# A change to a kernel

A Trainium2 kernel in raw Bass. Each change is traced through the code before it is run; then its result is given, and at the end why.

## The inputs

From the reference program:

~~~python
kernel_name = 'mk_prb_d1_jaxref_r8_6bd542'
~~~

The reference program's inputs, by name, type and shape:

~~~text
L0_attn_x: float32 [8, 512, 128]
L0_attn_delta: float32 [128, 2, 1]
L0_attn_alpha: float32 [128, 2, 1]
L0_attn_beta: float32 [128, 2, 1]
L0_attn_gamma: float32 [128, 2]
L0_attn_omega: float32 [128]
L0_ffn_Wg: float32 [4, 128, 4]
L0_ffn_bg: float32 [4, 4]
L0_ffn_W1: float32 [4, 128, 512]
L0_ffn_b1: float32 [4, 512]
L0_ffn_W2: float32 [4, 512, 128]
L0_ffn_b2: float32 [4, 128]
~~~

## The kernel

This version passes the check below.

~~~python
from contextlib import ExitStack
import concourse.bass as bass
from concourse import mybir
F32 = mybir.dt.float32
F32R = mybir.dt.float32r
I32 = mybir.dt.int32
ALU = mybir.AluOpType
ACT = mybir.ActivationFunctionType
AX_X = mybir.AxisListType.X
def ema_and_routed_ffn_kernel(nc, x, delta, alpha, beta, gamma, omega, Wg, bg, W1, b1, W2, b2, out):
    B, T, H = x.shape
    R, _, E = Wg.shape
    F = W1.shape[2]
    N = delta.shape[1]
    P = 128
    FC = F // P
    STEPS = E * FC
    TILES = T // P
    NTILES = B * TILES
    PAIRS = B // 2
    SLOTS = B * R
    LAG = 3
    ZR = 4
    YR = 2
    TR = 4
    CH = B * T // (SLOTS // 2)
    HALVES = T // CH
    LN_EPS = 1e-05
    RSQRT_MAGIC = 0x5F3759DF
    NEWTON = 3
    EARLY = 2
    PER_SLOT = 2
    INTAKE_SLOTS = (B - EARLY) * TILES // PER_SLOT
    EMA_SCALE = (1.0 / N) ** 0.5
    ROWS = E * FC + E + 1
    assert INTAKE_SLOTS % 2 == 0 and EARLY == 2
    assert H == P and T == 512 and SLOTS % 2 == 0 and HALVES == 2 and STEPS == 16
    HI_ON_DVE = (4,12,15)
    GATE_T_AT = 13
    TANH_AT = 12
    HI_ON_ACT = [j for j in range(STEPS) if j not in HI_ON_DVE]
    x_v = x.rearrange("b (t p) h -> b p t h", p=P)
    out_v = out.rearrange("b (t p) h -> b p t h", p=P)
    with ExitStack() as ctx:
        def sb(name, shape, dt=F32):
            return ctx.enter_context(nc.sbuf_tensor(name, shape, dt))
        def sem(name):
            return ctx.enter_context(nc.semaphore(name))
        x_tok = sb("x_tok", [P, NTILES, H])
        xn_early = sb("xn_early", [P, EARLY, TILES, H])
        xn_pair = sb("xn_pair", [P, PER_SLOT, H])
        xn_T = sb("xn_T", [P, B * T])
        state = sb("state", [P, B * T])
        attn_T = sb("attn_T", [P, B * T])
        w1_raw = sb("w1_raw", [P, E, F])
        w2_raw = sb("w2_raw", [P, E, FC, H])
        w1_hi = sb("w1_hi", [P, E, F], F32R)
        w1_lo = sb("w1_lo", [P, E, F], F32R)
        w2_hi = sb("w2_hi", [P, E, FC, H], F32R)
        w2_lo = sb("w2_lo", [P, E, FC, H], F32R)
        wg_raw = sb("wg_raw", [P, R, E])
        wg_split = sb("wg_split", [P, R, 2, E], F32R)
        bg_bc = sb("bg_bc", [P, R, E])
        rows = sb("rows", [ROWS, P])
        cols = sb("cols", [P, ROWS])
        cur_hi = sb("cur_hi", [P, 2, T], F32R)
        cur_lo = sb("cur_lo", [P, 2, T], F32R)
        h_hi = sb("h_hi", [P, ZR, T], F32R)
        h_lo = sb("h_lo", [P, ZR, T], F32R)
        lg = sb("lg", [P, TILES, E])
        top1 = sb("top1", [P, TILES])
        beats = sb("beats", [P, TILES, E, E])
        ties = sb("ties", [P, TILES, E, E])
        rank = sb("rank", [P, TILES, E])
        half_sel = sb("half_sel", [P, TILES, E])
        below = sb("below", [P, TILES, E])
        below_sel = sb("below_sel", [P, TILES, E])
        gap = sb("gap", [P, TILES])
        gate_arg = sb("gate_arg", [P, TILES, E])
        gate_tanh = sb("gate_tanh", [P, TILES, E])
        gate_w = sb("gate_w", [P, E, TILES])
        gate_T = sb("gate_T", [E * TILES, P])
        gate_rows = nc.dram_tensor("gate_rows", [E, T], F32, kind="Internal").ap()
        gate_bc = sb("gate_bc", [P, 2, E, T])
        weighted = sb("weighted", [P, TR, T])
        ident = sb("ident", [P, P])
        lower = sb("lower", [P, E, E])
        bn = sb("bn", [P, NTILES, 6])
        mv = sb("mv", [P, NTILES, 2])
        var_eps = sb("var_eps", [P, NTILES])
        half_bits = sb("half_bits", [P, NTILES], I32)
        newton = sb("newton", [P, NTILES])
        rstd = sb("rstd", [P, NTILES])
        ema_in = sb("ema_in", [P, 4, N])
        ema_e = sb("ema_e", [P, 2, N])
        ema_s = sb("ema_s", [P, 2, N])
        ema_pa = sb("ema_pa", [P, N])
        ema_q = sb("ema_q", [P, N])
        ema_c = sb("ema_c", [P, 3, N])
        omega_half = sb("omega_half", [P, 1])
        q_tab = sb("q_tab", [P, N, T])
        zeros = sb("zeros", [P, T])
        ema = sb("ema", [P, N, 1 + CH])
        pre = sb("pre", [P, CH])
        pre_tanh = sb("pre_tanh", [P, CH])
        warm = sb("warm", [P, 1])
        z = ctx.enter_context(nc.psum_tensor("z", [P, ZR, T], F32))
        y = ctx.enter_context(nc.psum_tensor("y", [P, YR, T], F32))
        misc = ctx.enter_context(nc.psum_tensor("misc", [P, 2, T], F32))
        b1_col = cols[:, 0:E * FC]
        b2_col = cols[:, E * FC:E * FC + E]
        omega_col = cols[:, E * FC + E:ROWS]
        x_in = [sem(f"x_in{b}") for b in range(EARLY + 1)]
        w1_in = [sem(f"w1_in{e}") for e in range(E)]
        w2_in = [sem(f"w2_in{e}") for e in range(E)]
        rows_in = sem("rows_in")
        gate_in = sem("gate_in")
        ema_coef_in = sem("ema_coef_in")
        out_done = sem("out_done")
        consts = sem("consts")
        stats = sem("stats")
        rstd_step = sem("rstd_step")
        xn_ready = sem("xn_ready")
        intake_xn = sem("intake_xn")
        intake_psum = sem("intake_psum")
        intake_T = sem("intake_T")
        intake_state = sem("intake_state")
        xnT_psum = sem("xnT_psum")
        xnT_ready = sem("xnT_ready")
        state_ready = sem("state_ready")
        cols_psum = sem("cols_psum")
        cols_ready = sem("cols_ready")
        w_hi = sem("w_hi")
        w_lo = sem("w_lo")
        wg_ready = sem("wg_ready")
        ema_exp = sem("ema_exp")
        ema_chain = sem("ema_chain")
        q_ready = sem("q_ready")
        z_full = sem("z_full")
        gelu_done = sem("gelu_done")
        hi_act = sem("hi_act")
        hi_dve = sem("hi_dve")
        lo_done = sem("lo_done")
        y_full = sem("y_full")
        combined = sem("combined")
        added = sem("added")
        cur_hi_ready = sem("cur_hi_ready")
        cur_ready = sem("cur_ready")
        lg_psum = sem("lg_psum")
        gate_step = sem("gate_step")
        gap_done = sem("gap_done")
        tanh_done = sem("tanh_done")
        gate_ready = sem("gate_ready")
        gateT_psum = sem("gateT_psum")
        gateT_ready = sem("gateT_ready")
        rows_out = sem("rows_out")
        bc_in = [sem(f"bc_in{e}") for e in range(E)]
        ema_step = sem("ema_step")
        pre_tanh_done = sem("pre_tanh_done")
        final_T = sem("final_T")
        final_psum = sem("final_psum")
        final_ready = sem("final_ready")
        GATE_STEPS = 12
        EMA_STEPS = 7
        def wait(eng, s, value):
            if not isinstance(value, int) or value > 0:
                eng.wait_ge(s, value)
        def block_of(k, parity):
            turn = (k - parity) // 2
            return 2 * (turn // R) + parity, turn % R
        def tokens(b, size=T):
            return bass.ds(b * size, size)
        def intake_tokens(k):
            return bass.ds((EARLY * TILES + PER_SLOT * (k - 1)) * P, PER_SLOT * P)
        def run_slots(eng, slot):
            slot(0, 0, first=True)
            with eng.Fori(0, INTAKE_SLOTS // 2) as i:
                slot(2 * i + 1, 1, intake=True)
                slot(2 * i + 2, 0, intake=True)
            with eng.Fori(INTAKE_SLOTS // 2, SLOTS // 2 - 1) as i:
                slot(2 * i + 1, 1)
                slot(2 * i + 2, 0)
            slot(SLOTS - 1, 1, last=True)
        block = ctx.enter_context(nc.Block())
        @block.sync
        def _(sp):
            def load_x(b):
                sp.dma_start(x_tok[:, b * TILES:(b + 1) * TILES, :], x_v[b]).then_inc(x_in[b], 16)
            def load_w2(e):
                sp.dma_start(w2_raw[:, e], W2[e].rearrange("(c p) h -> p c h", p=P)).then_inc(w2_in[e], 16)
            load_x(0)
            load_w2(0)
            load_x(1)
            for e in range(1, E):
                sp.dma_start(w1_raw[:, e], W1[e]).then_inc(w1_in[e], 16)
                load_w2(e)
            sp.dma_start(x_tok[:, EARLY * TILES:NTILES, :].rearrange("p (b t) h -> p b t h", t=TILES),
                         x[EARLY:B].rearrange("b (t p) h -> p b t h", p=P)).then_inc(x_in[EARLY], 16)
            count_regs = [sp.alloc_register(f"count{n}") for n in range(4)]
            def broadcast_gate(k, parity):
                counts = (k + 1, 16 * k, E * (k - 1), 16 * (k + 1))
                if not isinstance(k, int):
                    for register, count in zip(count_regs, counts):
                        sp.reg_mov(register, count)
                    counts = [sp.snap(register) for register in count_regs]
                transposed, last_in, used, in_dram = counts
                sp.wait_ge(gateT_ready, transposed)
                if not isinstance(k, int) or k > 0:
                    for e in range(E):
                        sp.wait_ge(bc_in[e], last_in)
                sp.dma_start(gate_rows.rearrange("e (t p) -> (e t) p", p=P), gate_T[:]).then_inc(rows_out, 16)
                if not isinstance(k, int) or k > 1:
                    sp.wait_ge(combined, used)
                sp.wait_ge(rows_out, in_dram)
                for e in range(E):
                    sp.dma_start(gate_bc[:, parity, e, :],
                                 gate_rows[e].partition_broadcast(P)).then_inc(bc_in[e], 16)
            broadcast_gate(0, 0)
            broadcast_gate(1, 1)
            with sp.Fori(1, SLOTS // 2) as i:
                broadcast_gate(2 * i, 0)
                broadcast_gate(2 * i + 1, 1)
            for b in range(B):
                sp.wait_ge(final_ready, b + 1)
                sp.dma_start(out_v[b], x_tok[:, b * TILES:(b + 1) * TILES, :]).then_inc(out_done, 16)
            sp.wait_ge(out_done, 16 * B)
        @block.gpsimd
        def _(pool):
            start_reg = pool.alloc_register("start_reg")
            pool.memset(ident[:], 0.0).then_inc(consts, 1)
            pool.wait_ge(consts, 1)
            pool.affine_select(out=ident[:], in_=ident[:], compare_op=ALU.not_equal, fill=1.0, base=0,
                               pattern=[[-1, P]], channel_multiplier=1).then_inc(consts, 1)
            pool.memset(lower[:], 0.0).then_inc(consts, 1)
            pool.wait_ge(consts, 3)
            pool.affine_select(out=lower[:], in_=lower[:], compare_op=ALU.is_ge, fill=1.0, base=0,
                               pattern=[[-1, E], [1, E]], channel_multiplier=0).then_inc(consts, 1)
            pool.memset(zeros[:], 0.0).then_inc(consts, 1)
            def tokens_after_wait(b):
                if isinstance(b, int):
                    return tokens(b)
                pool.reg_mov(start_reg, b * T)
                return bass.ds(pool.snap(start_reg, min_val=0, max_val=(B - 1) * T), T)
            def split_state(k, b, parity):
                pool.wait_ge(cur_hi_ready, k + 1)
                at = tokens_after_wait(b)
                pool.tensor_tensor(cur_lo[:, parity, :], state[:, at],
                                   cur_hi[:, parity, :].bitcast(F32), ALU.subtract).then_inc(cur_ready, 1)
            for e in range(E):
                pool.wait_ge(w_hi, 2 * e + 1)
                pool.tensor_tensor(w1_lo[:, e], w1_raw[:, e], w1_hi[:, e].bitcast(F32),
                                   ALU.subtract).then_inc(w_lo, 1)
                pool.wait_ge(w_hi, 2 * e + 2)
                pool.tensor_tensor(w2_lo[:, e], w2_raw[:, e], w2_hi[:, e].bitcast(F32),
                                   ALU.subtract).then_inc(w_lo, 1)
            def scan_multiplier():
                pool.wait_ge(consts, 5)
                pool.wait_ge(q_ready, 1)
                for n in range(N):
                    pool.tensor_scalar(q_tab[:, n, :], zeros[:], ema_q[:, n:n + 1], None, ALU.add).then_inc(consts, 1)
                pool.wait_ge(consts, 5 + N)
                pool.memset(q_tab[:, :, 0:1], 0.0).then_inc(q_ready, 1)
            def slot(k, parity, first=False, last=False, intake=False):
                b, _ = block_of(k, parity)
                if not first:
                    prev, _ = block_of(k - 1, 1 - parity)
                    pool.wait_ge(combined, E * k)
                    pool.wait_ge(added, E * k - 1)
                    at = tokens_after_wait(prev)
                    pool.tensor_tensor(state[:, at], state[:, at], weighted[:, E - 1, :],
                                       ALU.add).then_inc(added, 1)
                if not last:
                    nxt, _ = block_of(k + 1, 1 - parity)
                    split_state(k + 1, nxt, 1 - parity)
                if first:
                    scan_multiplier()
                for e in range(E - 1):
                    if e == 2 and intake:
                        pool.wait_ge(intake_T, k)
                        pool.reg_mov(start_reg, (EARLY * TILES + PER_SLOT * (k - 1)) * P)
                        at = bass.ds(pool.snap(start_reg, min_val=0, max_val=(B * T - PER_SLOT * P)), PER_SLOT * P)
                        pool.tensor_copy(state[:, at], xn_T[:, at]).then_inc(intake_state, 1)
                    if last and e >= 1:
                        pool.wait_ge(ema_step, EMA_STEPS * HALVES * (B - 1) + 1)
                        for f in range(0, B // 2) if e == 1 else range(B // 2, B - 1):
                            pool.wait_ge(added, E * k)
                            pool.tensor_tensor(state[:, tokens(f)], state[:, tokens(f)], attn_T[:, tokens(f)],
                                               ALU.add).then_inc(final_T, 1)
                    pool.wait_ge(combined, E * k + e + 1)
                    wait(pool, added, E * k + e)
                    at = tokens_after_wait(b)
                    pool.tensor_tensor(state[:, at], state[:, at], weighted[:, e, :],
                                       ALU.add).then_inc(added, 1)
            run_slots(pool, slot)
            pool.wait_ge(ema_step, EMA_STEPS * (SLOTS // 2) + 1)
            pool.wait_ge(added, E * SLOTS - 1)
            pool.tensor_tensor(state[:, tokens(B - 1)], state[:, tokens(B - 1)], attn_T[:, tokens(B - 1)],
                               ALU.add).then_inc(added, 1)
        @block.scalar
        def _(act):
            act.dma_start(w1_raw[:, 0], W1[0]).then_inc(w1_in[0], 16)
            act.dma_start(rows[0:E * FC, :], b1.rearrange("e (c p) -> (e c) p", p=P)).then_inc(rows_in, 16)
            act.dma_start(rows[E * FC:E * FC + E, :], b2).then_inc(rows_in, 16)
            act.dma_start(rows[E * FC + E:ROWS, :], omega.rearrange("(o p) -> o p", o=1)).then_inc(rows_in, 16)
            act.dma_start(wg_raw[:], Wg.rearrange("r h e -> h r e")).then_inc(gate_in, 16)
            act.dma_start(bg_bc[:].rearrange("p r e -> p (r e)"),
                          bg.rearrange("r e -> (r e)").partition_broadcast(P)).then_inc(gate_in, 16)
            for b, v in enumerate((delta, alpha, beta)):
                act.dma_start(ema_in[:, b, :], v.rearrange("d n o -> d (n o)")).then_inc(ema_coef_in, 16)
            act.dma_start(ema_in[:, 3, :], gamma).then_inc(ema_coef_in, 16)
            def split_weights_hi(e):
                act.wait_ge(w1_in[e], 16)
                nc.scalar.copy(w1_hi[:, e], w1_raw[:, e]).then_inc(w_hi, 1)
                act.wait_ge(w2_in[e], 16)
                nc.scalar.copy(w2_hi[:, e], w2_raw[:, e]).then_inc(w_hi, 1)
            def early_T(b):
                act.wait_ge(xnT_psum, b + 1)
                if b == 0:
                    act.wait_ge(cur_ready, 1)
                nc.scalar.copy(xn_T[:, tokens(b)], y[:, b, :]).then_inc(xnT_ready, 1)
                nc.scalar.copy(state[:, tokens(b)], y[:, b, :]).then_inc(state_ready, 1)
            split_weights_hi(0)
            act.wait_ge(cols_psum, 1)
            nc.scalar.copy(cols[:], misc[:, 0, 0:ROWS]).then_inc(cols_ready, 1)
            split_weights_hi(1)
            early_T(0)
            early_T(1)
            act.wait_ge(ema_coef_in, 16 * 4)
            nc.scalar.activation(ema_e[:], ema_in[:, 0:2, :], ACT.Exp, scale=-1.0).then_inc(ema_exp, 1)
            nc.scalar.activation(warm[:], ident[:, 0:1], ACT.Gelu_apprx_tanh)
            def gate_tanh_of(k):
                act.wait_ge(gate_step, GATE_STEPS * (k + 1))
                nc.scalar.activation(gate_tanh[:], gate_arg[:], ACT.Tanh).then_inc(tanh_done, 1)
            gate_tanh_of(0)
            def slot(k, parity, first=False, last=False, intake=False):
                for j in range(STEPS):
                    act.wait_ge(z_full, STEPS * k + j + 1)
                    nc.scalar.activation(z[:, j % ZR, :], z[:, j % ZR, :], ACT.Gelu_apprx_tanh,
                                         bias=b1_col[:, j:j + 1]).then_inc(gelu_done, 1)
                    if j == 11 and parity == 1:
                        c = (k - 1) // 2
                        act.wait_ge(ema_step, EMA_STEPS * (c + 1))
                        nc.scalar.activation(pre_tanh[:], pre[:], ACT.Tanh).then_inc(pre_tanh_done, 1)
                    if j == TANH_AT and not last:
                        gate_tanh_of(k + 1)
                    if j in HI_ON_ACT:
                        act.wait_ge(gelu_done, STEPS * k + j + 1)
                        nc.scalar.copy(h_hi[:, j % ZR, :], z[:, j % ZR, :]).then_inc(hi_act, 1)
                    if first and j in (1, 5):
                        split_weights_hi(2 + j // 4)
            act.wait_ge(cols_ready, 1)
            run_slots(act, slot)
        @block.vector
        def _(dve):
            def ln_stats(b):
                t0 = b * TILES
                def sums():
                    dve.wait_ge(x_in[min(b, EARLY)], 16)
                    for t in range(t0, t0 + TILES):
                        ins = dve.bn_stats(bn[:, t, :], x_tok[:, t, :])
                    ins.then_inc(stats, 1)
                def moments():
                    dve.wait_ge(stats, 3 * b + 1)
                    for t in range(t0, t0 + TILES):
                        ins = dve.bn_aggr(mv[:, t, :], bn[:, t, :])
                    ins.then_inc(stats, 1)
                    dve.wait_ge(stats, 3 * b + 2)
                    dve.tensor_scalar(var_eps[:, t0:t0 + TILES], mv[:, t0:t0 + TILES, 1], LN_EPS, None,
                                      ALU.add).then_inc(stats, 1)
                return [sums, moments]
            def ln_rsqrt(b0, b1, n0):
                at = slice(b0 * TILES, b1 * TILES)
                def guess():
                    dve.wait_ge(stats, 3 * b1)
                    dve.tensor_scalar(half_bits[:, at], var_eps[:, at].bitcast(I32), 1, None,
                                      ALU.logical_shift_right).then_inc(rstd_step, 1)
                    dve.wait_ge(rstd_step, n0 + 1)
                    dve.tensor_scalar(rstd[:, at].bitcast(I32), half_bits[:, at], -1.0, float(RSQRT_MAGIC),
                                      ALU.mult, ALU.add).then_inc(rstd_step, 1)
                def newton_step(i):
                    def op():
                        n = n0 + 2 + 3 * i
                        dve.wait_ge(rstd_step, n)
                        dve.scalar_tensor_tensor(out=newton[:, at], in0=rstd[:, at], scalar=-0.5, in1=rstd[:, at],
                                                 op0=ALU.mult, op1=ALU.mult).then_inc(rstd_step, 1)
                        dve.wait_ge(rstd_step, n + 1)
                        dve.tensor_tensor(newton[:, at], newton[:, at], var_eps[:, at],
                                          ALU.mult).then_inc(rstd_step, 1)
                        dve.wait_ge(rstd_step, n + 2)
                        dve.scalar_tensor_tensor(out=rstd[:, at], in0=newton[:, at], scalar=1.5, in1=rstd[:, at],
                                                 op0=ALU.add, op1=ALU.mult).then_inc(rstd_step, 1)
                    return op
                return [guess] + [newton_step(i) for i in range(NEWTON)]
            RSQRT_STEPS = 2 + 3 * NEWTON
            def ln_apply(b):
                dve.wait_ge(rstd_step, RSQRT_STEPS * (b + 1))
                for t in range(TILES):
                    n = b * TILES + t
                    ins = dve.tensor_scalar(xn_early[:, b, t, :], x_tok[:, n, :], mv[:, n, 0:1],
                                            rstd[:, n:n + 1], ALU.subtract, ALU.mult)
                ins.then_inc(xn_ready, 1)
            for b in range(EARLY):
                for op in ln_stats(b) + ln_rsqrt(b, b + 1, RSQRT_STEPS * b):
                    op()
                ln_apply(b)
                if b == 0:
                    dve.wait_ge(xnT_psum, 1)
                    dve.tensor_copy(cur_hi[:, 0, :], y[:, 0, :]).then_inc(cur_hi_ready, 1)
                    dve.wait_ge(cur_hi_ready, 1)
                    dve.tensor_tensor(cur_lo[:, 0, :], y[:, 0, :], cur_hi[:, 0, :].bitcast(F32),
                                      ALU.subtract).then_inc(cur_ready, 1)
            dve.wait_ge(gate_in, 32)
            dve.tensor_copy(wg_split[:, :, 0, :], wg_raw[:]).then_inc(wg_ready, 1)
            dve.wait_ge(wg_ready, 1)
            dve.tensor_tensor(wg_split[:, :, 1, :], wg_raw[:], wg_split[:, :, 0, :].bitcast(F32),
                              ALU.subtract).then_inc(wg_ready, 1)
            def ema_coefficients():
                dve.wait_ge(ema_exp, 1)
                dve.tensor_scalar(ema_s[:], ema_e[:], 1.0, None, ALU.add).then_inc(ema_chain, 1)
                dve.wait_ge(ema_chain, 1)
                dve.reciprocal(ema_e[:], ema_s[:]).then_inc(ema_chain, 1)
                dve.wait_ge(ema_chain, 2)
                dve.tensor_tensor(ema_pa[:], ema_e[:, 0, :], ema_e[:, 1, :], ALU.mult).then_inc(ema_chain, 1)
                dve.wait_ge(ema_chain, 3)
                dve.tensor_scalar(ema_q[:], ema_pa[:], -1.0, 1.0, ALU.mult, ALU.add).then_inc(q_ready, 1)
                dve.tensor_tensor(ema_c[:, 0, :], ema_e[:, 0, :], ema_in[:, 2, :], ALU.mult).then_inc(ema_chain, 1)
                dve.tensor_scalar(ema_c[:, 1, :], ema_in[:, 3, :], EMA_SCALE, 0.5, ALU.mult,
                                  ALU.mult).then_inc(ema_chain, 1)
                dve.wait_ge(ema_chain, 5)
                dve.tensor_tensor(ema_c[:, 2, :], ema_c[:, 0, :], ema_c[:, 1, :], ALU.mult).then_inc(ema_chain, 1)
                dve.wait_ge(cols_ready, 1)
                dve.tensor_scalar(omega_half[:], omega_col, 0.5, None, ALU.mult).then_inc(ema_chain, 1)
            def gate_ops(k, rnd):
                g0 = GATE_STEPS * k
                def logits_a():
                    dve.wait_ge(lg_psum, k + 1)
                    bias = bg_bc[:, bass.ds(rnd, 1), :].broadcast_to([P, TILES, E])
                    dve.tensor_tensor(lg[:], lg_ps[:, :, 0, :], bias, ALU.add).then_inc(gate_step, 1)
                def logits_b():
                    dve.wait_ge(gate_step, g0 + 1)
                    dve.tensor_tensor(lg[:], lg_ps[:, :, 1, :], lg[:], ALU.add).then_inc(gate_step, 1)
                def top():
                    dve.wait_ge(gate_step, g0 + 2)
                    dve.tensor_reduce(top1[:], lg[:], AX_X, ALU.max).then_inc(gate_step, 1)
                def rank_beats():
                    other = lg[:].unsqueeze(2).broadcast_to([P, TILES, E, E])
                    mine = lg[:].unsqueeze(3).broadcast_to([P, TILES, E, E])
                    dve.tensor_tensor(beats[:], other, mine, ALU.is_gt).then_inc(gate_step, 1)
                def rank_ties():
                    other = lg[:].unsqueeze(2).broadcast_to([P, TILES, E, E])
                    mine = lg[:].unsqueeze(3).broadcast_to([P, TILES, E, E])
                    dve.tensor_tensor(ties[:], other, mine, ALU.is_equal).then_inc(gate_step, 1)
                def rank_low_ties():
                    dve.wait_ge(gate_step, g0 + 5)
                    dve.tensor_tensor(ties[:], ties[:], lower[:].unsqueeze(1).broadcast_to([P, TILES, E, E]),
                                      ALU.mult).then_inc(gate_step, 1)
                def rank_all():
                    dve.wait_ge(gate_step, g0 + 6)
                    dve.tensor_tensor(beats[:], beats[:], ties[:], ALU.add).then_inc(gate_step, 1)
                def ranks():
                    dve.wait_ge(gate_step, g0 + 7)
                    dve.tensor_reduce(rank[:], beats[:], AX_X, ALU.add).then_inc(gate_step, 1)
                def distance():
                    dve.tensor_tensor(below[:], lg[:], top1[:].unsqueeze(2).broadcast_to([P, TILES, E]),
                                      ALU.subtract).then_inc(gate_step, 1)
                def selected():
                    dve.wait_ge(gate_step, g0 + 8)
                    dve.tensor_scalar(half_sel[:], rank[:], 2.0, 0.5, ALU.is_lt, ALU.mult).then_inc(gate_step, 1)
                def selected_distance():
                    dve.wait_ge(gate_step, g0 + 10)
                    dve.tensor_tensor(below_sel[:], below[:], half_sel[:], ALU.mult).then_inc(gate_step, 1)
                def distance_of_two():
                    dve.wait_ge(gate_step, g0 + 11)
                    dve.tensor_reduce(gap[:], below_sel[:], AX_X, ALU.add).then_inc(gap_done, 1)
                def softmax_arg():
                    dve.wait_ge(gap_done, k + 1)
                    dve.tensor_tensor(gate_arg[:], below[:], gap[:].unsqueeze(2).broadcast_to([P, TILES, E]),
                                      ALU.subtract).then_inc(gate_step, 1)
                return [[logits_a, logits_b], [top, rank_beats, rank_ties], [rank_low_ties, rank_all],
                        [ranks, distance, selected], [selected_distance, distance_of_two, softmax_arg]]
            def gate_weights(k):
                dve.wait_ge(tanh_done, k + 1)
                dve.scalar_tensor_tensor(out=gate_w[:].rearrange("p e t -> p t e"), in0=gate_tanh[:], scalar=1.0,
                                         in1=half_sel[:], op0=ALU.add, op1=ALU.mult).then_inc(gate_ready, 1)
            def gate_T_copy(k):
                dve.wait_ge(gateT_psum, k + 1)
                wait(dve, rows_out, 16 * k)
                dve.tensor_copy(gate_T[:], misc[0:E * TILES, 0, 0:P]).then_inc(gateT_ready, 1)
            lg_ps = misc[:, 1, 0:TILES * 2 * E].rearrange("p (t s e) -> p t s e", t=TILES, s=2)
            for ops in gate_ops(0, 0):
                for op in ops:
                    op()
            gate_weights(0)
            gate_T_copy(0)
            def split_state_hi(k, b, parity):
                dve.tensor_copy(cur_hi[:, parity, :], state[:, tokens(b)]).then_inc(cur_hi_ready, 1)
            def combine(k, e, parity):
                dve.wait_ge(y_full, E * k + e + 1)
                dve.wait_ge(bc_in[e], 16 * (k + 1))
                if e < E - 1 or isinstance(k, int):
                    wait(dve, added, E * k + e + 1 - TR)
                dve.scalar_tensor_tensor(out=weighted[:, e, :], in0=y[:, e % YR, :], scalar=b2_col[:, e:e + 1],
                                         in1=gate_bc[:, parity, e, :], op0=ALU.add,
                                         op1=ALU.mult).then_inc(combined, 1)
            dve.memset(ema[:, :, 0:1], 0.0).then_inc(ema_step, 1)
            def attention(c):
                s0 = EMA_STEPS * c + 1
                chunk = tokens(c, CH)
                half = tokens(c % HALVES, CH)
                def scan(n):
                    def op():
                        dve.wait_ge(q_ready, 2)
                        dve.wait_ge(ema_step, s0)
                        dve.tensor_tensor_scan(ema[:, n, 1:1 + CH], q_tab[:, n, half], xn_T[:, chunk],
                                               ema[:, n, 0:1], ALU.mult, ALU.add).then_inc(ema_step, 1)
                    return op
                def residual():
                    dve.tensor_scalar(pre[:], xn_T[:, chunk], omega_half[:], None, ALU.mult).then_inc(ema_step, 1)
                def carry():
                    dve.wait_ge(ema_step, s0 + 2)
                    dve.tensor_copy(ema[:, :, 0:1], ema[:, :, CH:CH + 1]).then_inc(ema_step, 1)
                def mix(n):
                    def op():
                        dve.wait_ge(ema_step, s0 + 4 + n)
                        dve.scalar_tensor_tensor(out=pre[:], in0=ema[:, n, 1:1 + CH], scalar=ema_c[:, 2, n:n + 1],
                                                 in1=pre[:], op0=ALU.mult, op1=ALU.add).then_inc(ema_step, 1)
                    return op
                def silu():
                    dve.wait_ge(pre_tanh_done, c + 1)
                    dve.scalar_tensor_tensor(out=attn_T[:, chunk], in0=pre_tanh[:], scalar=1.0, in1=pre[:],
                                             op0=ALU.add, op1=ALU.mult).then_inc(ema_step, 1)
                return [[scan(0)], [scan(1)], [residual, carry], [mix(0)], [mix(1)], [silu]]
            def slot(k, parity, first=False, last=False, intake=False):
                extra = {}
                if first:
                    for b in range(EARLY, B):
                        extra.setdefault(2 * b - 3, []).append(ln_stats(b)[0])
                        extra.setdefault(2 * b - 2, []).append(ln_stats(b)[1])
                    guess, *newton_steps = ln_rsqrt(EARLY, B, RSQRT_STEPS * EARLY)
                    extra.setdefault(13, []).append(guess)
                    extra[14] = newton_steps[:1]
                    extra[15] = newton_steps[1:]
                    extra[0] = [ema_coefficients]
                if last:
                    for b in range(B - 1):
                        extra.setdefault(min(10 + b, 15), []).append(lambda b=b: final_add(b))
                if not last:
                    nxt, rnd = block_of(k + 1, 1 - parity)
                    def next_state():
                        if first:
                            dve.wait_ge(state_ready, 2)
                        else:
                            dve.wait_ge(added, E * k)
                            dve.wait_ge(z_full, STEPS * k)
                        split_state_hi(k + 1, nxt, 1 - parity)
                    extra.setdefault(3, []).append(next_state)
                    for n, ops in enumerate(gate_ops(k + 1, rnd)):
                        extra.setdefault(6 + n, []).extend(ops)
                    extra.setdefault(13, []).append(lambda: gate_weights(k + 1))
                    extra.setdefault(15, []).append(lambda: gate_T_copy(k + 1))
                if intake:
                    tile = EARLY * TILES + PER_SLOT * (k - 1)
                    def intake_apply():
                        if parity == 1:
                            dve.wait_ge(rstd_step, RSQRT_STEPS * (EARLY + 1))
                        for t in range(PER_SLOT):
                            ins = dve.tensor_scalar(xn_pair[:, t, :], x_tok[:, bass.ds(tile + t, 1), :],
                                                    mv[:, bass.ds(tile + t, 1), 0], rstd[:, bass.ds(tile + t, 1)],
                                                    ALU.subtract, ALU.mult)
                        ins.then_inc(intake_xn, 1)
                    def intake_copy():
                        dve.wait_ge(intake_psum, k)
                        dve.tensor_scalar(xn_T[:, intake_tokens(k)], misc[:, 1, 0:PER_SLOT * P], 1.0, None,
                                          ALU.mult).then_inc(intake_T, 1)
                    extra.setdefault(4, []).append(intake_apply)
                    extra.setdefault(11, []).append(intake_copy)
                if parity == 1:
                    for j, ops in zip((0, 2, 3, 5, 8, 14), attention((k - 1) // 2)):
                        extra.setdefault(j, []).extend(ops)
                for j in range(STEPS):
                    if j in HI_ON_DVE:
                        dve.wait_ge(gelu_done, STEPS * k + j + 1)
                        dve.tensor_copy(h_hi[:, j % ZR, :], z[:, j % ZR, :]).then_inc(hi_dve, 1)
                        n = HI_ON_DVE.index(j)
                        dve.wait_ge(hi_dve, len(HI_ON_DVE) * k + n + 1)
                    else:
                        dve.wait_ge(hi_act, len(HI_ON_ACT) * k + HI_ON_ACT.index(j) + 1)
                    dve.tensor_tensor(h_lo[:, j % ZR, :], z[:, j % ZR, :], h_hi[:, j % ZR, :].bitcast(F32),
                                      ALU.subtract).then_inc(lo_done, 1)
                    if j == 1 and not first:
                        combine(k - 1, E - 1, 1 - parity)
                    if j % FC == 2 and j > FC:
                        combine(k, j // FC - 1, parity)
                    for op in extra.get(j, []):
                        op()
            def final_add(b):
                dve.wait_ge(final_psum, b + 1)
                xs = x_tok[:, b * TILES:(b + 1) * TILES, :].rearrange("p t h -> p (t h)")
                src = misc[:, b % 2, :] if b < B - 1 else z[:, 0, :]
                dve.tensor_tensor(xs, src, xs, ALU.add).then_inc(final_ready, 1)
            run_slots(dve, slot)
            combine(SLOTS - 1, E - 1, 1)
            dve.wait_ge(combined, E * SLOTS)
            dve.wait_ge(added, E * SLOTS)
            dve.tensor_tensor(state[:, tokens(B - 1)], state[:, tokens(B - 1)], weighted[:, E - 1, :],
                              ALU.add).then_inc(final_T, 1)
            final_add(B - 1)
        @block.tensor
        def _(pe):
            pe.wait_ge(consts, 2)
            pe.wait_ge(rows_in, 48)
            pe.transpose(misc[:, 0, 0:ROWS], rows[:], ident[0:ROWS, 0:ROWS]).then_inc(cols_psum, 1)
            def early_transpose(b):
                pe.wait_ge(xn_ready, b + 1)
                for t in range(TILES):
                    ins = pe.transpose(y[:, b, t * P:(t + 1) * P], xn_early[:, b, t, :], ident[:])
                ins.then_inc(xnT_psum, 1)
            def intake_transpose(k):
                pe.wait_ge(intake_xn, k)
                pe.wait_ge(gate_step, GATE_STEPS * (k + 1) + 2)
                for t in range(PER_SLOT):
                    ins = pe.transpose(misc[:, 1, t * P:(t + 1) * P], xn_pair[:, t, :], ident[:])
                ins.then_inc(intake_psum, 1)
            def final_transpose(b):
                pe.wait_ge(final_T, b + 1)
                if 2 <= b < B - 1:
                    pe.wait_ge(final_ready, b - 1)
                dst = misc[:, b % 2, :] if b < B - 1 else z[:, 0, :]
                for t in range(TILES):
                    ins = pe.transpose(dst[:, t * P:(t + 1) * P],
                                       state[:, b * T + t * P:b * T + (t + 1) * P], ident[:])
                ins.then_inc(final_psum, 1)
            def logits(k, rnd, parity):
                pe.wait_ge(cur_ready, k + 1)
                if isinstance(k, int) and k == 0:
                    pe.wait_ge(wg_ready, 2)
                for t in range(TILES):
                    w = wg_split[:, bass.ds(rnd, 1), :, :].rearrange("p r s e -> p (r s e)")
                    dst = misc[:, 1, t * 2 * E:(t + 1) * 2 * E]
                    pe.matmul(dst, cur_hi[:, parity, t * P:(t + 1) * P], w, start=True, stop=False)
                    ins = pe.matmul(dst, cur_lo[:, parity, t * P:(t + 1) * P], w, start=False, stop=True)
                ins.then_inc(lg_psum, 1)
            def gate_transpose(k):
                pe.wait_ge(gate_ready, k + 1)
                if isinstance(k, int) and k == 0:
                    pe.wait_ge(cols_ready, 1)
                else:
                    pe.wait_ge(gateT_ready, k)
                pe.transpose(misc[0:E * TILES, 0, 0:P], gate_w[:].rearrange("p e t -> p (e t)"),
                             ident[:]).then_inc(gateT_psum, 1)
            def up(j, parity):
                e, c = divmod(j, FC)
                hi, lo = (w[:, e, c * P:(c + 1) * P] for w in (w1_hi, w1_lo))
                dst = z[:, j % ZR, :]
                pe.matmul(dst, hi, cur_hi[:, parity, :], start=True, stop=False)
                pe.matmul(dst, hi, cur_lo[:, parity, :], start=False, stop=False)
                pe.matmul(dst, lo, cur_hi[:, parity, :], start=False, stop=True).then_inc(z_full, 1)
            def down(k, j):
                e, c = divmod(j, FC)
                pe.wait_ge(lo_done, STEPS * k + j + 1)
                if c == 0:
                    wait(pe, combined, E * k + e + 1 - YR)
                hi, lo = (w[:, e, c, :] for w in (w2_hi, w2_lo))
                dst = y[:, e % YR, :]
                pe.matmul(dst, hi, h_hi[:, j % ZR, :], start=(c == 0), stop=False)
                pe.matmul(dst, hi, h_lo[:, j % ZR, :], start=False, stop=False)
                ins = pe.matmul(dst, lo, h_hi[:, j % ZR, :], start=False, stop=(c == FC - 1))
                if c == FC - 1:
                    ins.then_inc(y_full, 1)
            early_transpose(0)
            pe.wait_ge(cur_ready, 1)
            pe.wait_ge(w_lo, 1)
            for j in range(LAG):
                up(j, 0)
            early_transpose(1)
            logits(0, 0, 0)
            gate_transpose(0)
            pe.wait_ge(state_ready, EARLY)
            def slot(k, parity, first=False, last=False, intake=False):
                for j in range(STEPS):
                    if first and (j + LAG) % FC == 0 and j + LAG < STEPS:
                        pe.wait_ge(w_lo, 2 * ((j + LAG) // FC) + 1)
                    if first and j % FC == 0:
                        pe.wait_ge(w_lo, 2 * (j // FC) + 2)
                    if j + LAG < STEPS:
                        up(j + LAG, parity)
                    elif not last:
                        up(j + LAG - STEPS, 1 - parity)
                    down(k, j)
                    if j == 5 and not last:
                        logits(k + 1, block_of(k + 1, 1 - parity)[1], 1 - parity)
                    if j == 7 and intake:
                        intake_transpose(k)
                    if j == GATE_T_AT and not last:
                        gate_transpose(k + 1)
                    if last and j >= 9:
                        final_transpose(j - 9)
            run_slots(pe, slot)
            final_transpose(B - 1)
_INS = ['L0_attn_x', 'L0_attn_delta', 'L0_attn_alpha', 'L0_attn_beta', 'L0_attn_gamma', 'L0_attn_omega',
        'L0_ffn_Wg', 'L0_ffn_bg', 'L0_ffn_W1', 'L0_ffn_b1', 'L0_ffn_W2', 'L0_ffn_b2']
_OUTS = [((8, 512, 128), 'float32')]
def kernel(**inputs):
    import numpy as _np
    import concourse.bacc as _bacc
    from concourse import mybir as _mybir
    from concourse.bass_utils import run_bass_kernel_spmd as _run
    nc = _bacc.Bacc("TRN2", target_bir_lowering=False, num_devices=1)
    arrays, args = {}, []
    for name in _INS:
        a = _np.ascontiguousarray(inputs[name])
        arrays[f"in_{name}_dram"] = a
        args.append(nc.dram_tensor(f"in_{name}_dram", a.shape, _mybir.dt.from_np(a.dtype), kind="ExternalInput").ap())
    for i, (shape, dtype) in enumerate(_OUTS):
        dt = _mybir.dt.from_np(_np.dtype(dtype))
        args.append(nc.dram_tensor(f"out_{i}_dram", shape, dt, kind="ExternalOutput").ap())
    ema_and_routed_ffn_kernel(nc, *args)
    r = _run(nc, [arrays], core_ids=[0])
    got = tuple(r.results[0][f"out_{i}_dram"] for i in range(len(_OUTS)))
    return got[0]
~~~

## The check

Each version is built for the chip and then run in the instruction-level simulator with its race detector on. The run must end, and the outputs must be finite and agree with the reference within bounds. A version can fail by a data race, a semaphore race, a deadlock, NaN or inf, wrong values, a read of memory that it has not written, or a refusal by the build. The simulator fills memory that was never written with NaN and refuses most reads of bytes that still belong to an earlier tile.

## Change 1, to the kernel above

~~~diff
--- before.py
+++ after.py
@@ -35,9 +35,10 @@
     ROWS = E * FC + E + 1
     assert INTAKE_SLOTS % 2 == 0 and EARLY == 2
     assert H == P and T == 512 and SLOTS % 2 == 0 and HALVES == 2 and STEPS == 16
-    HI_ON_DVE = (4,12,15)
+    HI_ON_DVE = (3, 12)
     GATE_T_AT = 13
     TANH_AT = 12
+    EARLY_T_AT = 1
     HI_ON_ACT = [j for j in range(STEPS) if j not in HI_ON_DVE]
     x_v = x.rearrange("b (t p) h -> b p t h", p=P)
     out_v = out.rearrange("b (t p) h -> b p t h", p=P)
@@ -231,6 +232,12 @@
             pool.wait_ge(consts, 1)
             pool.affine_select(out=ident[:], in_=ident[:], compare_op=ALU.not_equal, fill=1.0, base=0,
                                pattern=[[-1, P]], channel_multiplier=1).then_inc(consts, 1)
+            pool.dma_start(wg_raw[:], Wg.rearrange("r h e -> h r e")).then_inc(gate_in, 16)
+            pool.dma_start(bg_bc[:].rearrange("p r e -> p (r e)"),
+                           bg.rearrange("r e -> (r e)").partition_broadcast(P)).then_inc(gate_in, 16)
+            for b, v in enumerate((delta, alpha, beta)):
+                pool.dma_start(ema_in[:, b, :], v.rearrange("d n o -> d (n o)")).then_inc(ema_coef_in, 16)
+            pool.dma_start(ema_in[:, 3, :], gamma).then_inc(ema_coef_in, 16)
             pool.memset(lower[:], 0.0).then_inc(consts, 1)
             pool.wait_ge(consts, 3)
             pool.affine_select(out=lower[:], in_=lower[:], compare_op=ALU.is_ge, fill=1.0, base=0,
@@ -302,12 +309,6 @@
             act.dma_start(rows[0:E * FC, :], b1.rearrange("e (c p) -> (e c) p", p=P)).then_inc(rows_in, 16)
             act.dma_start(rows[E * FC:E * FC + E, :], b2).then_inc(rows_in, 16)
             act.dma_start(rows[E * FC + E:ROWS, :], omega.rearrange("(o p) -> o p", o=1)).then_inc(rows_in, 16)
-            act.dma_start(wg_raw[:], Wg.rearrange("r h e -> h r e")).then_inc(gate_in, 16)
-            act.dma_start(bg_bc[:].rearrange("p r e -> p (r e)"),
-                          bg.rearrange("r e -> (r e)").partition_broadcast(P)).then_inc(gate_in, 16)
-            for b, v in enumerate((delta, alpha, beta)):
-                act.dma_start(ema_in[:, b, :], v.rearrange("d n o -> d (n o)")).then_inc(ema_coef_in, 16)
-            act.dma_start(ema_in[:, 3, :], gamma).then_inc(ema_coef_in, 16)
             def split_weights_hi(e):
                 act.wait_ge(w1_in[e], 16)
                 nc.scalar.copy(w1_hi[:, e], w1_raw[:, e]).then_inc(w_hi, 1)
@@ -320,18 +321,18 @@
                 nc.scalar.copy(xn_T[:, tokens(b)], y[:, b, :]).then_inc(xnT_ready, 1)
                 nc.scalar.copy(state[:, tokens(b)], y[:, b, :]).then_inc(state_ready, 1)
             split_weights_hi(0)
+            act.wait_ge(ema_coef_in, 16 * 4)
+            nc.scalar.activation(ema_e[:], ema_in[:, 0:2, :], ACT.Exp, scale=-1.0).then_inc(ema_exp, 1)
+            act.wait_ge(consts, 2)
+            nc.scalar.activation(warm[:], ident[:, 0:1], ACT.Gelu_apprx_tanh)
             act.wait_ge(cols_psum, 1)
             nc.scalar.copy(cols[:], misc[:, 0, 0:ROWS]).then_inc(cols_ready, 1)
             split_weights_hi(1)
             early_T(0)
-            early_T(1)
-            act.wait_ge(ema_coef_in, 16 * 4)
-            nc.scalar.activation(ema_e[:], ema_in[:, 0:2, :], ACT.Exp, scale=-1.0).then_inc(ema_exp, 1)
-            nc.scalar.activation(warm[:], ident[:, 0:1], ACT.Gelu_apprx_tanh)
+            split_weights_hi(2)
             def gate_tanh_of(k):
                 act.wait_ge(gate_step, GATE_STEPS * (k + 1))
                 nc.scalar.activation(gate_tanh[:], gate_arg[:], ACT.Tanh).then_inc(tanh_done, 1)
-            gate_tanh_of(0)
             def slot(k, parity, first=False, last=False, intake=False):
                 for j in range(STEPS):
                     act.wait_ge(z_full, STEPS * k + j + 1)
@@ -346,8 +347,12 @@
                     if j in HI_ON_ACT:
                         act.wait_ge(gelu_done, STEPS * k + j + 1)
                         nc.scalar.copy(h_hi[:, j % ZR, :], z[:, j % ZR, :]).then_inc(hi_act, 1)
-                    if first and j in (1, 5):
-                        split_weights_hi(2 + j // 4)
+                    if first and j == 0:
+                        gate_tanh_of(0)
+                    if first and j == 1:
+                        split_weights_hi(3)
+                    if first and j == EARLY_T_AT + 1:
+                        early_T(1)
             act.wait_ge(cols_ready, 1)
             run_slots(act, slot)
         @block.vector
@@ -370,27 +375,30 @@
                 return [sums, moments]
             def ln_rsqrt(b0, b1, n0):
                 at = slice(b0 * TILES, b1 * TILES)
-                def guess():
+                def half():
                     dve.wait_ge(stats, 3 * b1)
                     dve.tensor_scalar(half_bits[:, at], var_eps[:, at].bitcast(I32), 1, None,
                                       ALU.logical_shift_right).then_inc(rstd_step, 1)
+                def guess():
                     dve.wait_ge(rstd_step, n0 + 1)
                     dve.tensor_scalar(rstd[:, at].bitcast(I32), half_bits[:, at], -1.0, float(RSQRT_MAGIC),
                                       ALU.mult, ALU.add).then_inc(rstd_step, 1)
                 def newton_step(i):
-                    def op():
-                        n = n0 + 2 + 3 * i
+                    n = n0 + 2 + 3 * i
+                    def square():
                         dve.wait_ge(rstd_step, n)
                         dve.scalar_tensor_tensor(out=newton[:, at], in0=rstd[:, at], scalar=-0.5, in1=rstd[:, at],
                                                  op0=ALU.mult, op1=ALU.mult).then_inc(rstd_step, 1)
+                    def times_var():
                         dve.wait_ge(rstd_step, n + 1)
                         dve.tensor_tensor(newton[:, at], newton[:, at], var_eps[:, at],
                                           ALU.mult).then_inc(rstd_step, 1)
+                    def update():
                         dve.wait_ge(rstd_step, n + 2)
                         dve.scalar_tensor_tensor(out=rstd[:, at], in0=newton[:, at], scalar=1.5, in1=rstd[:, at],
                                                  op0=ALU.add, op1=ALU.mult).then_inc(rstd_step, 1)
-                    return op
-                return [guess] + [newton_step(i) for i in range(NEWTON)]
+                    return [square, times_var, update]
+                return [half, guess] + [op for i in range(NEWTON) for op in newton_step(i)]
             RSQRT_STEPS = 2 + 3 * NEWTON
             def ln_apply(b):
                 dve.wait_ge(rstd_step, RSQRT_STEPS * (b + 1))
@@ -399,21 +407,19 @@
                     ins = dve.tensor_scalar(xn_early[:, b, t, :], x_tok[:, n, :], mv[:, n, 0:1],
                                             rstd[:, n:n + 1], ALU.subtract, ALU.mult)
                 ins.then_inc(xn_ready, 1)
-            for b in range(EARLY):
-                for op in ln_stats(b) + ln_rsqrt(b, b + 1, RSQRT_STEPS * b):
-                    op()
-                ln_apply(b)
-                if b == 0:
-                    dve.wait_ge(xnT_psum, 1)
-                    dve.tensor_copy(cur_hi[:, 0, :], y[:, 0, :]).then_inc(cur_hi_ready, 1)
-                    dve.wait_ge(cur_hi_ready, 1)
-                    dve.tensor_tensor(cur_lo[:, 0, :], y[:, 0, :], cur_hi[:, 0, :].bitcast(F32),
-                                      ALU.subtract).then_inc(cur_ready, 1)
+            for op in ln_stats(0) + ln_rsqrt(0, 1, 0):
+                op()
+            ln_apply(0)
             dve.wait_ge(gate_in, 32)
             dve.tensor_copy(wg_split[:, :, 0, :], wg_raw[:]).then_inc(wg_ready, 1)
             dve.wait_ge(wg_ready, 1)
             dve.tensor_tensor(wg_split[:, :, 1, :], wg_raw[:], wg_split[:, :, 0, :].bitcast(F32),
                               ALU.subtract).then_inc(wg_ready, 1)
+            dve.wait_ge(xnT_psum, 1)
+            dve.tensor_copy(cur_hi[:, 0, :], y[:, 0, :]).then_inc(cur_hi_ready, 1)
+            dve.wait_ge(cur_hi_ready, 1)
+            dve.tensor_tensor(cur_lo[:, 0, :], y[:, 0, :], cur_hi[:, 0, :].bitcast(F32),
+                              ALU.subtract).then_inc(cur_ready, 1)
             def ema_coefficients():
                 dve.wait_ge(ema_exp, 1)
                 dve.tensor_scalar(ema_s[:], ema_e[:], 1.0, None, ALU.add).then_inc(ema_chain, 1)
@@ -487,11 +493,15 @@
                 wait(dve, rows_out, 16 * k)
                 dve.tensor_copy(gate_T[:], misc[0:E * TILES, 0, 0:P]).then_inc(gateT_ready, 1)
             lg_ps = misc[:, 1, 0:TILES * 2 * E].rearrange("p (t s e) -> p t s e", t=TILES, s=2)
-            for ops in gate_ops(0, 0):
-                for op in ops:
-                    op()
-            gate_weights(0)
-            gate_T_copy(0)
+            for op in ln_stats(1):
+                op()
+            dve.wait_ge(consts, 4)
+            first_gate = [op for ops in gate_ops(0, 0) for op in ops]
+            second_rsqrt = ln_rsqrt(1, 2, RSQRT_STEPS)
+            for n in range(max(len(first_gate), len(second_rsqrt))):
+                for ops in (first_gate, second_rsqrt):
+                    if n < len(ops):
+                        ops[n]()
             def split_state_hi(k, b, parity):
                 dve.tensor_copy(cur_hi[:, parity, :], state[:, tokens(b)]).then_inc(cur_hi_ready, 1)
             def combine(k, e, parity):
@@ -536,11 +546,13 @@
                     for b in range(EARLY, B):
                         extra.setdefault(2 * b - 3, []).append(ln_stats(b)[0])
                         extra.setdefault(2 * b - 2, []).append(ln_stats(b)[1])
-                    guess, *newton_steps = ln_rsqrt(EARLY, B, RSQRT_STEPS * EARLY)
-                    extra.setdefault(13, []).append(guess)
-                    extra[14] = newton_steps[:1]
-                    extra[15] = newton_steps[1:]
-                    extra[0] = [ema_coefficients]
+                    rsqrt_ops = ln_rsqrt(EARLY, B, RSQRT_STEPS * EARLY)
+                    extra.setdefault(13, []).extend(rsqrt_ops[:5])
+                    extra[14] = rsqrt_ops[5:8]
+                    extra[15] = rsqrt_ops[8:]
+                    extra[0] = [lambda: gate_weights(0), lambda: ln_apply(1)]
+                    extra[1].insert(0, lambda: gate_T_copy(0))
+                    extra[2].insert(0, ema_coefficients)
                 if last:
                     for b in range(B - 1):
                         extra.setdefault(min(10 + b, 15), []).append(lambda b=b: final_add(b))
@@ -610,6 +622,9 @@
             pe.wait_ge(consts, 2)
             pe.wait_ge(rows_in, 48)
             pe.transpose(misc[:, 0, 0:ROWS], rows[:], ident[0:ROWS, 0:ROWS]).then_inc(cols_psum, 1)
+            def warm_up(count):
+                for _ in range(count):
+                    pe.transpose(z[:, ZR - 1, 0:P], ident[:], ident[:])
             def early_transpose(b):
                 pe.wait_ge(xn_ready, b + 1)
                 for t in range(TILES):
@@ -667,26 +682,30 @@
                 ins = pe.matmul(dst, lo, h_hi[:, j % ZR, :], start=False, stop=(c == FC - 1))
                 if c == FC - 1:
                     ins.then_inc(y_full, 1)
+            warm_up(24)
             early_transpose(0)
-            pe.wait_ge(cur_ready, 1)
+            warm_up(8)
+            logits(0, 0, 0)
             pe.wait_ge(w_lo, 1)
             for j in range(LAG):
                 up(j, 0)
-            early_transpose(1)
-            logits(0, 0, 0)
             gate_transpose(0)
-            pe.wait_ge(state_ready, EARLY)
+            pe.wait_ge(state_ready, 1)
             def slot(k, parity, first=False, last=False, intake=False):
                 for j in range(STEPS):
                     if first and (j + LAG) % FC == 0 and j + LAG < STEPS:
                         pe.wait_ge(w_lo, 2 * ((j + LAG) // FC) + 1)
                     if first and j % FC == 0:
                         pe.wait_ge(w_lo, 2 * (j // FC) + 2)
+                    if first and j == FC:
+                        pe.wait_ge(state_ready, EARLY)
                     if j + LAG < STEPS:
                         up(j + LAG, parity)
                     elif not last:
                         up(j + LAG - STEPS, 1 - parity)
                     down(k, j)
+                    if first and j == EARLY_T_AT:
+                        early_transpose(1)
                     if j == 5 and not last:
                         logits(k + 1, block_of(k + 1, 1 - parity)[1], 1 - parity)
                     if j == 7 and intake:
~~~

### Trace

1. Hunks in order.
- `HI_ON_DVE` becomes (3, 12), so `HI_ON_ACT` has 14 entries; touches `h_hi`, `hi_act`, `hi_dve`. New name `EARLY_T_AT = 1`.
- The `wg_raw`, `bg_bc` and `ema_in` loads move from the scalar queue to the gpsimd queue; `gate_in`, `ema_coef_in`.
- Scalar prologue: Exp and `warm` move earlier with a new `consts` wait; `early_T(1)` and `gate_tanh_of(0)` move into slot 0; `split_weights_hi(2)` moves to the prologue and (3) to j=1.
- `ln_rsqrt` is cut into 11 single ops; `rstd_step` counts are involved.
- Vector prologue: block 0 only, then `wg_split`, then `cur_hi`/`cur_lo`; the first gate is interleaved with block 1's rsqrt.
- Slot 0 extras: `gate_weights(0)`, `ln_apply(1)`, `gate_T_copy(0)`, `ema_coefficients`.
- Tensor: `warm_up` writes z bank 3; `logits(0)` moves earlier; `early_transpose(1)` moves to slot 0, j=1, into y bank 1; `state_ready` waits are split into 1 and 2.

2. Split counts. STEPS=16, E=4, FC=4. In slot k, `hi_act` gains 14 and `hi_dve` gains 2. The waits are `len(HI_ON_ACT) * k + index + 1` and `len(HI_ON_DVE) * k + n + 1`, so slot 0 j=3 waits `hi_dve` 1, j=12 waits 2; slot 1 j=3 waits 3; the last slot follows the same formula. The two lists partition 0..15.

3. Does a moved `h_hi` writer lose its WAR guard? `h_hi[:, j % ZR]` was last read by `down(j-4)`. Either writer sits behind z_full j+1, set by `up(j)`, which is issued on the tensor queue after `down(j-4)`. The Trainium skill's tensor engine page says MATMULs start and complete in program order. z bank reuse: `up(j)` follows `down(j-4)`, which waited lo_done for j-4, after both z readers. Both directions are covered for j=3 on Vector and j=4, j=15 on Scalar.

4. Moved loads. `gate_in` still totals 32 and is waited at 32; `ema_coef_in` totals 64 and is waited at 64. Both are full totals, so partial increments of two DMAs cannot satisfy them. No cast or transpose is involved, and destinations are SBUF. `bg_bc` is first read in `logits_a`, after the Vector `gate_in` 32. `ema_in` rows 2 and 3 are read after `ema_exp`, itself after 64.

5. `consts` waits. Order of increments: ident 1, 2; lower 3, 4; zeros 5, all on the Pool queue. Scalar waits 2 before reading `ident`; Vector waits 4 before `rank_low_ties` reads `lower`. Could zeros' increment stand in for lower's second? It comes from a later instruction on the same engine, and an instruction completes only when all eight cores are done, in per-core FIFO order, so the fourth increment belongs to the affine_select. No stale `lower`.

6. Vector prologue. `ln_stats(0)` gives stats 3; `half` waits 3, and rstd_step runs 1..11; `ln_apply(0)` waits 11 and sets xn_ready 1. Then gate_in, `wg_ready` 2, xnT_psum 1 from `early_transpose(0)`, then cur_hi_ready 1 and cur_ready 1. The tensor queue needs only xn_ready 1 from Vector for that transpose. Next `ln_stats(1)`: sums wait x_in[1], moments wait 4 and 5, total 6.

7. Interleave. `first_gate` has 13 ops and `second_rsqrt` 11. With n0=11, half makes 12, guess waits 12, square waits 13, times_var 14, update 15, and so on to 22. Gate waits count only `gate_step`, whose relative order is unchanged. `logits_a` waits lg_psum 1: `logits(0)` now follows `warm_up(8)` and needs cur_ready 1 and wg_ready 2, both earlier on Vector. No cycle.

8. Does slot 0 deadlock, given `gate_weights(0)` moved past step 0? Tensor: `up(0..2)` set z_full 3, then `gate_transpose(0)` waits gate_ready 1. Scalar prologue: splits 0 and 1, cols, `early_T(0)` on cur_ready 1, split 2; then j=0 gelu on z_full 1, hi copy, and `gate_tanh_of(0)` on gate_step 12, complete before Vector's slots. Vector j=0: hi_act 1, lo_done 1, then `gate_weights(0)` on tanh_done 1, and `ln_apply(1)` on rstd_step 22 sets xn_ready 2. Tensor gets gate_ready 1 with cols_ready already set, and gateT_psum 1 feeds `gate_T_copy(0)` at Vector j=1. The chain moves forward.

9. Tensor slot 0. j=0: w_lo 2, `up(3)`, `down(0)` on lo_done 1. j=1: w_lo 3 needs split 1, done in the prologue; `up(4)`, `down(1)` on lo_done 2, which Vector sets before its j=1 extra; then `early_transpose(1)` on xn_ready 2. Scalar j=1 does split 3, j=2 reads xnT_psum 2 and sets state_ready 2. Vector j=3 `next_state` waits state_ready 2, and Scalar's j=2 needs nothing from Vector j=3. Tensor j=4 waits state_ready 2, then `up(7)`. w_lo 5 at j=5 needs split 2, and w_lo 7 at j=9 split 3. Pool's weight loop ends after split 3 and then serves cur_hi_ready 2. No cycle here.

10. y banks. Bank 0: does `down(0,0)` overwrite before readers finish? `pe.wait_ge(state_ready, 1)` covers both Scalar copies in Scalar's strict FIFO, and cur_ready 1 in `logits(0)` covers Vector. Scalar against Vector reads: `early_T(0)` waits cur_ready 1. Bank 1: written at j=1, read by Scalar at j=2, rewritten by `down(4)` only after `pe.wait_ge(state_ready, EARLY)`; meanwhile `down(2)` and `down(3)` write bank 0.

11. `warm_up` writes fp32 transposes of `ident` into z bank 3, after consts 2; nobody reads that bank until `up(3)` overwrites it with start=True on the same engine. The values never reach an output.

12. misc banks. Bank 0: `gate_transpose(0)` waits cols_ready 1, so Scalar's read is done; `gate_transpose(1)` waits gateT_ready 1. Bank 1: `logits(1)` at j=5 waits cur_ready 2, which follows Vector's j=3, after `logits_a` and `logits_b` of gate 0.

13. Gate buffers across slots. `gate_tanh` is rewritten at Scalar j=12 after gate_step 24, which follows `gate_weights(0)` on Vector. `half_sel` is rewritten from j=9, after Vector's gateT_psum 1 wait at j=1, which follows gate_ready 1 from `gate_weights(0)`. `gate_w` is rewritten at j=13, after Vector's gateT_psum 1 wait at j=1.

14. Dictionary keys. ln_stats for b=2..7 fills 1..12, so assignment to 0, 14 and 15 loses nothing, and `extra[1]` and `extra[2]` exist for `insert`. Later 13 and 15 get `setdefault` appends. rsqrt slices 5+3+3 cover 11 ops, n0=22, ending at 33; stats reaches 24 at j=12, before `half`. `intake_apply` in slot 1 waits 33.

15. Late coefficient uses. `ema_coefficients` at j=2 needs ema_exp and cols_ready, both set. Pool's `scan_multiplier` uses q_ready 1 after `split_state(1)`; slot 1's scan waits q_ready 2. `combine(0, 0)` at j=6 reads cols after the j=2 wait and `gate_bc` after bc_in.

16. Weighing. No race, cycle or unwritten read remains. The riskiest new access is the transpose of block 1 into y bank 1 inside slot 0, closed by `pe.wait_ge(state_ready, EARLY)` at j == FC. Arithmetic is unchanged apart from which engine rounds `h_hi`, and `h_lo` subtracts the actual rounded value. The forecast is a pass.

Verdict before the run: it passes the check (chance of passing: 88 in 100).

### Result

The version passed the check.

## Why change 1 passed

A near version failed with a data race:

~~~text
RaceCondition: Single-core race (core 0)
READ(ident) without proper synchronization with prior op WRITE(ident) which is Pool instruction #7, but this READ is only synchronized with Pool instructions through #5.
Prior Instruction I-174 :  PL TensorScalarAffineSelect out=[dt.float32@ident_set:[[128, 128], [1, 128]]] in=[R[Pool_val_1065353216_175], dt.float32@ident_set:[[128, 128], [1, 128]]] base=0 pattern=[[-1, 128]] channel_multiplier=1 compare_op=AluOpType.not_equal fill_value=nan  update:S[consts]++1
Current Instruction I-616 : ACT Activation out=[dt.float32@warm_set:[[1, 128], [1, 1]]] in=[dt.float32@ident_set:[[128, 128], [1, 1]], 0, 1, 0] func=ActivationFunctionType.Gelu_apprx_tanh 
~~~

From that version to this one:

~~~diff
--- before.py
+++ after.py
@@ -324,4 +324,5 @@
             act.wait_ge(ema_coef_in, 16 * 4)
             nc.scalar.activation(ema_e[:], ema_in[:, 0:2, :], ACT.Exp, scale=-1.0).then_inc(ema_exp, 1)
+            act.wait_ge(consts, 2)
             nc.scalar.activation(warm[:], ident[:, 0:1], ACT.Gelu_apprx_tanh)
             act.wait_ge(cols_psum, 1)
@@ -495,4 +496,5 @@
             for op in ln_stats(1):
                 op()
+            dve.wait_ge(consts, 4)
             first_gate = [op for ops in gate_ops(0, 0) for op in ops]
             second_rsqrt = ln_rsqrt(1, 2, RSQRT_STEPS)
~~~

The pass depends on ordering lost through moved code and restored by `act.wait_ge(consts, 2)`; that the second added wait is needed too is inferred. In the kernel before the change, `warm` read `ident` after `act.wait_ge(cols_psum, 1)`, and the tensor queue raises `cols_psum` only after `pe.wait_ge(consts, 2)`. The change puts the `warm` activation ahead of the `cols_psum` wait, so `act.wait_ge(consts, 2)` must order it directly.

The near version lacks that line. Its message pairs I-174, the Pool affine_select that writes `ident` and updates `consts`, with I-616, the `warm` activation. The `ema_coef_in` wait does not help although those DMAs now follow the affine_select in Pool program order: the message says the read is synchronized only through Pool #5, while the write is #7. The rule is inferred from the message: completion of a DMA issued later on a queue does not show that an earlier compute instruction there finished, if the queue had not waited for it before issuing the DMA.

The second added line, `dve.wait_ge(consts, 4)`, covers `lower`. Formerly `logits(0)` followed `pe.wait_ge(w_lo, 1)`, and Pool raises `w_lo` after writing `lower`; now `logits(0)` precedes that wait. A race on `lower` without the added line is likely but not run.

On a chip. No chip run of this version is shown, and a pass in the simulator leaves that open.

The trace in hindsight. The forecast was right. Step 5 decided it: "Scalar waits 2 before reading `ident`; Vector waits 4 before `rank_low_ties` reads `lower`" matches both added lines. It left unsaid which older waits had covered these reads. One clause is false: step 7 says "Gate waits count only `gate_step`", but `logits_a` waits `lg_psum`, as the step itself goes on to say, and `softmax_arg` waits `gap_done`; the order of those increments is unchanged too, so its conclusion stands. The recounts agree: 14 and 2 `h_hi` writers, 13 gate and 11 rsqrt ops, `rstd_step` 22 and 33, `stats` 24, `w_lo` 3, 5 and 7. Step 16 names y bank 1 as the riskiest access; the near run failed at `ident` instead. The pass settles, for the simulator only, the doubts over deadlock in slot 0 and the y and misc bank reuse. No step rested on left-out lines.

To carry over. When a read is moved ahead of a wait, or a producer ahead of another engine's wait, list what that wait ordered transitively, constants included. Completion of a DMA issued from a queue did not count in the checker as completion of earlier compute on that queue that the queue had not waited for before issuing the DMA.
